# A change to a kernel

A Trainium2 kernel in raw Bass. Each change is traced through the code before it is run; then its result is given, and at the end why.

## The inputs

From the reference program:

~~~python
kernel_name = 'mk_flamingo_gated_d1_seqx_r8_9343a5'
~~~

The reference program's inputs, by name, type and shape:

~~~text
x: float32 [8, 128, 512]
ctx_4096: float32 [8, 128, 512]
mask_BxSxS2_ff1: float32 [8, 128, 128]
g_xattn: float32 [1]
g_ffn: float32 [1]
L0_xattn_wq: float32 [512, 4096]
L0_xattn_wk: float32 [512, 1024]
L0_xattn_wv: float32 [512, 1024]
L0_xattn_wo: float32 [4096, 512]
L0_ffn_W_gate: float32 [1376, 512]
L0_ffn_W_up: float32 [1376, 512]
L0_ffn_W_down: float32 [512, 1376]
~~~

## The kernel

This version passes the check below. Parts that the changes do not touch are left out, as marked.

~~~python
from contextlib import ExitStack
import concourse.bass as bass
from concourse import mybir
P = 128
F32 = mybir.dt.float32
F32R = mybir.dt.float32r
ALU = mybir.AluOpType
ACT = mybir.ActivationFunctionType
AX_X = mybir.AxisListType.X
LN_EPS = 1e-5
MASKED = -1e9
NO_BOUND = 3e38
WARM = 8
RING = 7
AHEAD = 5
# ... lines 16 to 21 stand in the diff
    ctx_t: bass.AP,
    mask: bass.AP,
# ... lines 24 to 32 left out
):
    B, S, DM = x.shape
    KC = DM // P
    G = wk.shape[0]
    HPG = wo.shape[1]
    FC = w_ffn.shape[0]
    HALF = B // 2
# ... lines 40 to 46 stand in the diff
    rope_order += [(g, half, j) for g in range(1, G) for half in range(2) for j in range(1 + HPG)]
    rope_no = {unit: n for n, unit in enumerate(rope_order)}
    def rope_units(g, b):
        if g + 1 == G:
            return []
        half, h = b // HALF, b % HALF
# ... lines 53 to 57 left out
        at = slot_of(u + AHEAD - 3)
# ... lines 59 to 62 left out
    def first_weights(u):
        g, b = slot_of(u)
        out = []
        at = slot_of(u + AHEAD - 3)
        if at:
# ... lines 68 to 70 left out
            if br >= 5 and gr + 2 < G:
                out += ([("k", gr + 2, 0)] if br == 5 else []) + [("q", gr + 2, br - 5)]
        if b in (1, 2) and g % 2 == 0 and g // 2 + 1 < PAIRS:
# ... lines 74 to 93 stand in the diff
    pool_blocks = [blk for blk in blocks if blk not in dve_blocks]
    with ExitStack() as ctx:
        def sb(name, shape, dt=F32):
            return ctx.enter_context(nc.sbuf_tensor(name, shape, dt))
        def sem(name):
            return ctx.enter_context(nc.semaphore(name))
        xn_hi = sb("xn_hi", [P, 2, KC, ROWS], F32R)
        xn_lo = sb("xn_lo", [P, 2, KC, ROWS], F32R)
        c_hi = sb("c_hi", [P, 2, KC, ROWS], F32R)
        c_lo = sb("c_lo", [P, 2, KC, ROWS], F32R)
        wq_hi = sb("wq_hi", [P, HPG, KC * P], F32R)
        wq_lo = sb("wq_lo", [P, HPG, KC * P], F32R)
        wk_hi = sb("wk_hi", [P, KC * P], F32R)
        wk_lo = sb("wk_lo", [P, KC * P], F32R)
        wv_hi = sb("wv_hi", [P, KC, 2 * P], F32R)
        wv_lo = sb("wv_lo", [P, KC, 2 * P], F32R)
        wo_hi = sb("wo_hi", [P, WO_SLOTS, DM], F32R)
        wo_lo = sb("wo_lo", [P, WO_SLOTS, DM], F32R)
        v_hi = sb("v_hi", [P, B, 2 * P], F32R)
        v_lo = sb("v_lo", [P, B, 2 * P], F32R)
        pt_hi = sb("pt_hi", [P, HPG * P], F32R)
        pt_lo = sb("pt_lo", [P, HPG * P], F32R)
        ot_hi = sb("ot_hi", [P, 2, HPG * P], F32R)
        ot_lo = sb("ot_lo", [P, 2, HPG * P], F32R)
        acc = sb("acc", [P, B, DM])
        raw = sb("raw", [P, RING, DM])
        q_rot = sb("q_rot", [P, 2, HPG, ROWS])
        k_rot = sb("k_rot", [P, 2, ROWS])
        bound = sb("bound", [P, B, S])
        tables = sb("tables", [P, 4, P])
        cos_q, sin_q, cos_k, sin_k = (tables[:, n, :] for n in range(4))
        idn = sb("idn", [P, P])
        swap = sb("swap", [P, 2, ROWS])
        rope_c = sb("rope_c", [P, 2, ROWS])
        rope_s = sb("rope_s", [P, 2, ROWS])
        prob = sb("prob", [P, 2, HPG, P])
        turned = sb("turned", [P, HPG * P])
        pt_raw = sb("pt_raw", [P, 2, HPG * P])
        nmax = sb("nmax", [P, 4, HPG])
        rsum = sb("rsum", [P, 4, HPG])
        rinv = sb("rinv", [P, 4, HPG])
# ... lines 135 to 142 left out
        gate_tanh = sb("gate_tanh", [P, 2])
        rows_first = prob[:, 0:2, :, :].rearrange("p n h k -> p n (h k)")
        rows_last = q_rot[:, 0, 0:2, :]
        p_scratch = nc.dram_tensor("p_scratch", (P_SLOTS, P, HPG * P), F32, kind="Internal").ap()
        bank = [ctx.enter_context(nc.psum_tensor(f"bank{n}", [P, 512], F32)) for n in range(8)]
        ps_rope = [bank[0], bank[1]]
        ps_v_first = [bank[2], bank[7], bank[5], bank[6]]
        ps_v = bank[2]
# ... lines 151 to 169 stand in the diff
        w_in = [sem(f"w_in{n}") for n in range(RING)]
        out_stored = sem("out_stored")
        w_hi_ok, w_lo_ok, w_lo_dve_ok = sem("w_hi_ok"), sem("w_lo_ok"), sem("w_lo_dve_ok")
        c_hi_ok, c_lo_ok, c_lo_dve_ok = sem("c_hi_ok"), sem("c_lo_ok"), sem("c_lo_dve_ok")
        ln_stats, ln_aggr, ln_var, ln_rstd, ln_shift, ln_rows = (
            sem(n) for n in ("ln_stats", "ln_aggr", "ln_var", "ln_rstd", "ln_shift", "ln_rows"))
        half_ok = sem("half_ok")
        xt_done, xn_hi_ok, xn_lo_ok = sem("xt_done"), sem("xn_hi_ok"), sem("xn_lo_ok")
        bound_cmp, bound_ok, tanh_ok = sem("bound_cmp"), sem("bound_ok"), sem("tanh_ok")
        rope_done, swap_ok, cos_ok, sin_ok, rot_ok = (
            sem(n) for n in ("rope_done", "swap_ok", "cos_ok", "sin_ok", "rot_ok"))
        v_done, v_hi_ok, v_lo_ok = sem("v_done"), sem("v_hi_ok"), sem("v_lo_ok")
        s_done, s_bound_ok, s_max_ok, exp_ok, rinv_ok, prob_ok = (
            sem(n) for n in ("s_done", "s_bound_ok", "s_max_ok", "exp_ok", "rinv_ok", "prob_ok"))
        turned_ok, pt_hi_ok, pt_lo_ok = sem("turned_ok"), sem("pt_hi_ok"), sem("pt_lo_ok")
        p_out = [sem(f"p_out{n}") for n in range(P_SLOTS)]
# ... lines 186 to 194 stand in the diff
            return ap.bitcast(F32)
        def part(t, b):
            return t[:, b // HALF, :, (b % HALF) * P:(b % HALF + 1) * P]
        def c_raw(b):
            return q_rot[:, b // HALF, b % HALF, :]
        def chunks(ap):
            return ap.rearrange("p (k r) -> p k r", k=KC)
# ... lines 202 to 209 left out
        def rotated(unit):
            g, half, j = unit
# ... lines 212 to 214 left out
        def weight(blk, hi):
            kind, n, m = blk
            if kind == "q":
                return (wq_hi if hi else wq_lo)[:, m, :]
            if kind == "k":
                return (wk_hi if hi else wk_lo)[:, :]
            if kind == "v":
# ... lines 222 to 229 stand in the diff
            return w_lo_ok, pool_blocks.index(blk) + 1
        block = ctx.enter_context(nc.Block())
        @block.sync
        def _(sp):
# ... lines 234 to 237 left out
            def load_w(blk):
                n = block_no[blk]
                kind, i, m = blk
                if n >= RING:
                    sp.wait_ge(*weight_split(blocks[n - RING]))
                if kind == "q":
                    of = wq[i, m]
                elif kind == "k":
                    of = wk[i]
                elif kind == "v":
                    of = wv[i, m]
# ... lines 249 to 255 stand in the diff
                sp.wait_ge(turned_ok, u + 1)
                if u >= P_SLOTS:
                    sp.wait_ge(p_in[n], 16 * 4 * (u // P_SLOTS))
                sp.dma_start(p_scratch[n], turned[:, :]).then_inc(p_out[n], 16)
# ... lines 260 to 306 left out
            for u in range(UNITS):
                if u + 3 < UNITS:
                    put_probs(u + 3)
                if u + 2 < UNITS:
                    for blk in slot_weights(u + 2):
# ... lines 312 to 321 stand in the diff
                store(b)
            sp.wait_ge(out_stored, 16 * B)
        @block.tensor
        def _(pe):
            def product(out_ps, lhs, rhs, first=True, last=True):
                (lh, ll), (rh, rl) = lhs, rhs
                pe.matmul(out_ps, lh, rh, start=first, stop=False)
                pe.matmul(out_ps, lh, rl, start=False, stop=False)
                return pe.matmul(out_ps, ll, rh, start=False, stop=last)
            def weights_ready(blk):
                pe.wait_ge(*weight_split(blk))
            def context_ready(b):
                if b in C_DVE:
                    pe.wait_ge(c_lo_dve_ok, C_DVE.index(b) + 1)
                else:
                    pe.wait_ge(c_lo_ok, C_POOL.index(b) + 1)
            def keep_clock(products):
                for _ in range(products):
                    pe.matmul(bank[3][:, 0:P], idn[:, :], idn[:, :], start=True, stop=True)
# ... lines 341 to 359 stand in the diff
                    context_ready(b)
                    weights_ready(("v", 0, 1))
                    if b >= 4:
                        pe.wait_ge(v_lo_ok, b - 3)
                    ps = ps_v_first[b % 4]
                else:
                    weights_ready(("v", pair, 1))
                    pe.wait_ge(v_lo_ok, n)
                    ps = ps_v
                for k in range(KC):
                    mm = product(ps[:, 0:2 * P], (part(c_hi, b)[:, k, :], part(c_lo, b)[:, k, :]),
# ... lines 371 to 406 left out
            def project_out(u):
                pe.wait_ge(ot_lo_ok, u + 1)
                if u >= 1:
                    pe.wait_ge(acc_ok, u)
                for h in range(HPG):
                    w = ("o", u // B, h)
                    weights_ready(w)
# ... lines 414 to 457 stand in the diff
                project_v(0, b)
# ... lines 459 to 491 left out
            for u in range(UNITS):
# ... lines 493 to 501 left out
                    project_rope(unit)
# ... lines 503 to 523 stand in the diff
                act.wait_ge(c_in[b], 16)
                act.activation(part(c_hi, b), chunks(c_raw(b)), ACT.Copy).then_inc(c_hi_ok, 1)
            def split_w(blk):
                n = block_no[blk]
                kind, i, m = blk
                act.wait_ge(w_in[n % RING], 16 * (n // RING + 1))
                if kind == "v" and i >= 1:
                    act.wait_ge(v_done, i * B)
                elif kind == "k" and i >= 1:
                    act.wait_ge(rope_done, rope_no[(i - 1, 1, 0)] + 1)
                elif kind == "q" and i >= 1:
                    act.wait_ge(rope_done, rope_no[(i - 1, 1, 1 + m)] + 1)
# ... lines 536 to 553 stand in the diff
            def first_row(b):
                act.wait_ge(ln_shift, b // HALF + 1)
                if b >= 2:
                    act.wait_ge(xt_done, b - 1)
                act.activation(rows_first[:, b % 2, :], acc[:, b, :], ACT.Identity,
                               bias=shift[:, b:b + 1], scale=rstd[:, b:b + 1]).then_inc(ln_rows, 1)
# ... lines 560 to 572 stand in the diff
                act.wait_ge(rope_done, n + 1)
# ... lines 574 to 576 left out
                act.activation(swap[P // 2:P, n % 2, :], ps[0:P // 2, :], ACT.Copy).then_inc(swap_ok, 1)
            def take_v(pair, b):
                n = pair * B + b
                ps = ps_v_first[b % 4] if pair == 0 else ps_v
# ... lines 581 to 590 left out
            def normalise(u):
                act.wait_ge(rinv_ok, u + 1)
                for h in range(HPG):
                    p1 = prob[:, u % 2, h, :]
                    e = act.activation(p1, p1, ACT.Copy, scale=rinv[:, u % 4, h:h + 1])
                e.then_inc(prob_ok, 1)
# ... lines 597 to 678 left out
            for u in range(UNITS):
# ... lines 680 to 683 left out
                for blk in first_weights(u):
                    split_w(blk)
                if u + AHEAD - 1 < UNITS:
# ... lines 687 to 693 stand in the diff
                if g == G - 1 and 2 <= b <= 5:
                    last_row(b - 2)
# ... lines 696 to 722 stand in the diff
                return dve.tensor_tensor(out_lo, whole, f32(hi), ALU.subtract)
            def split_c(b):
                dve.wait_ge(c_hi_ok, b + 1)
                sub(part(c_lo, b), chunks(c_raw(b)), part(c_hi, b)).then_inc(c_lo_dve_ok, 1)
            def split_w(blk):
                n = block_no[blk]
                dve.wait_ge(w_hi_ok, n + 1)
                sub(weight(blk, False), raw[:, n % RING, :], weight(blk, True)).then_inc(w_lo_dve_ok, 1)
# ... lines 731 to 739 left out
            def ln_add_eps(b0, b1, aggregated):
                dve.wait_ge(ln_aggr, aggregated)
                dve.tensor_scalar(minus_mean[:, b0:b1], meanvar[:, b0:b1, 0], -1.0, None, ALU.mult)
                dve.tensor_scalar(vareps[:, b0:b1], meanvar[:, b0:b1, 1], LN_EPS, None, ALU.add).then_inc(ln_var, 1)
            def split_xn(b, total, ps):
                dve.wait_ge(xn_hi_ok, total + 1)
# ... lines 746 to 753 stand in the diff
                if n >= 2:
                    dve.wait_ge(rot_ok, n - 1)
                dve.tensor_tensor(heads(rope_c[:, n % 2, :]), heads(ps_rope[n % 2][:, :]),
                                  over_heads(cos_k if unit[2] == 0 else cos_q), ALU.mult).then_inc(cos_ok, 1)
# ... lines 758 to 862 left out
            for u in range(UNITS):
# ... lines 864 to 877 left out
                if g % 2 == 1 and g // 2 + 1 < PAIRS:
# ... lines 879 to 906 stand in the diff
                return pool.tensor_tensor(out_lo, whole, f32(hi), ALU.subtract)
            def split_c(b):
                pool.wait_ge(c_hi_ok, b + 1)
                sub(part(c_lo, b), chunks(c_raw(b)), part(c_hi, b)).then_inc(c_lo_ok, 1)
# ... lines 911 to 917 stand in the diff
                                   ALU.pow).then_inc(ln_rstd, 1)
                pool.wait_ge(ln_rstd, count)
                pool.tensor_tensor(shift[:, b0:b1], minus_mean[:, b0:b1], rstd[:, b0:b1],
                                   ALU.mult).then_inc(ln_shift, 1)
            def ln_last(b):
                pool.wait_ge(ln_aggr, B + b + 1)
                pool.tensor_scalar(minus_mean[:, b:b + 1], meanvar[:, b:b + 1, 0], -1.0, None, ALU.mult)
                pool.tensor_scalar(vareps[:, b:b + 1], meanvar[:, b:b + 1, 1], LN_EPS, None, ALU.add).then_inc(ln_var, 1)
                ln_scale(b, b + 1, 2 + b + 1)
            def rotate(unit):
                n = rope_no[unit]
# ... lines 929 to 934 stand in the diff
            pool.memset(minus_half[:, :], -0.5).then_inc(half_ok, 1)
# ... lines 936 to 964 left out
            for u in range(UNITS):
# ... lines 966 to 981 stand in the diff
    cos, sin = np.cos(ang), np.sin(ang)
# ... lines 983 to 986 left out
def kernel(x, ctx_4096, mask_BxSxS2_ff1, g_xattn, g_ffn, L0_xattn_wq, L0_xattn_wk, L0_xattn_wv, L0_xattn_wo,
# ... lines 988 to 994 left out
    B, S, DM = x.shape
    KC, G = DM // P, wk.shape[1] // P
    HPG = wq.shape[1] // (G * P)
    F = w_gate.shape[0]
    FC = -(-F // P)
# ... lines 1000 to 1005 left out
    down = np.pad(w_down.T, ((0, pad), (0, 0))).reshape(FC, P, DM)
# ... lines 1007 to 1028 left out
~~~

## The check

Each version is built for the chip and then run in the instruction-level simulator with its race detector on. The run must end, and the outputs must be finite and agree with the reference within bounds. A version can fail by a data race, a semaphore race, a deadlock, NaN or inf, wrong values, a read of memory that it has not written, or a refusal by the build. The simulator fills memory that was never written with NaN and refuses most reads of bytes that still belong to an earlier tile.

## Change 1, to the kernel above

~~~diff
--- before.py
+++ after.py
@@ -16,6 +16,8 @@
 BLK = 32
 P_SLOTS = 4
 WO_SLOTS = 6
+AHEAD_GATE = 4
+PAST = 5
 def gated_cross_attention_block(
     nc: bass.Bass,
     x: bass.AP,
@@ -40,7 +42,6 @@
     ROWS = HALF * S
     UNITS = G * B
     PAIRS = G // 2
-    STEPS = 2 * FC
     assert S == P and ROWS == 512 and DM == 512 and HPG == 4 and B == 8 and G == 8
     rope_order = [(0, 0, 0), (0, 1, 0)]
     rope_order += [(0, half, 1 + h) for half in range(2) for h in range(HPG)]
@@ -74,20 +75,29 @@
             out += [("v", g // 2 + 1, b - 1)]
         if b in (5, 7) and g + 1 < G:
             out += [("o", g + 1, (b - 5) // 2)]
-        if 1 <= b <= 5 and g == G - 1:
-            out += [[("gate", 0, 0), ("up", 0, 0), ("gate", 1, 0), ("up", 1, 0), ("down", 0, 0)][b - 1]]
+        if 1 <= b <= 3 and g == G - 1:
+            out += [[("first", 0, 0), ("first", 1, 0), ("down", 0, 0)][b - 1]]
         return out
     def slot_weights(u):
         return first_weights(u) + later_weights(u)
-    def step_weights(t):
-        blocks = [("down", t + 1, 0)] if t + 1 < STEPS else []
-        return blocks + ([("gate", t + 2, 0), ("up", t + 2, 0)] if t + 2 < STEPS else [])
+    bridge_weights = [("first", 2, 0), ("gate", 0, 0), ("up", 0, 0), ("first", 3, 0), ("first", 4, 0)]
+    def step_weights(f):
+        out = [("gate", f + 1, 0), ("up", f + 1, 0)] if f + 1 < FC else []
+        out += [("first", f + AHEAD_GATE + 1, 0)] if f + AHEAD_GATE + 1 < FC else []
+        return out + [("down", f + 1, 0)]
+    def down_of(n):
+        if n in (FC - 1, FC):
+            return (1, 0) if n == FC - 1 else (0, FC - 1)
+        return n // FC, n % FC
+    last_weights = [("down", n, 0) for n in range(FC + 1, 2 * FC)]
     blocks = [("v", 0, 0), ("v", 0, 1), ("k", 0, 0)] + [("q", 0, h) for h in range(HPG)]
     blocks += [("o", 0, h) for h in range(HPG)] + [("k", 1, 0)] + [("q", 1, h) for h in range(HPG)]
     for u in range(UNITS):
         blocks += slot_weights(u)
-    for t in range(STEPS):
-        blocks += step_weights(t)
+    blocks += bridge_weights
+    for f in range(FC):
+        blocks += step_weights(f)
+    blocks += last_weights
     block_no = {blk: n for n, blk in enumerate(blocks)}
     assert len(block_no) == len(blocks)
     dve_blocks = [("v", 0, 0), ("v", 0, 1), ("k", 0, 0)] + [("o", 0, h) for h in range(HPG)]
@@ -151,19 +161,40 @@
         ps_s = [bank[3], bank[7]]
         ps_o, ps_wo = bank[5], bank[6]
         ps_x_first = [bank[4], bank[3]]
-        ps_x_last = [bank[0], bank[1], bank[0], bank[1], bank[3], bank[4], bank[7], bank[2]]
-        ps_gate = [bank[0], bank[1]]
-        ps_up = [bank[2], bank[7]]
-        ps_y = [bank[5], bank[6], bank[3], bank[4]]
-        FW = 3 * DM
+        ps_x_last = [bank[2], bank[4], bank[2], bank[4], bank[3], bank[7], bank[2], bank[4]]
+        ps_1 = [bank[f % 2] if f < AHEAD_GATE else bank[0] for f in range(FC)]
+        ps_7, ps_64, ps_53 = bank[1], bank[3], bank[7]
+        ps_y = [[bank[5], bank[6], bank[2], bank[4]], [bank[0], bank[1], bank[3], bank[7]]]
+        HB = 2 * P
         flat_hi = c_hi[:, :, :, :].rearrange("p a k r -> p (a k r)")
         flat_lo = c_lo[:, :, :, :].rearrange("p a k r -> p (a k r)")
-        fw_hi = [flat_hi[:, n * FW:(n + 1) * FW] for n in range(2)]
-        fw_lo = [flat_lo[:, n * FW:(n + 1) * FW] for n in range(2)]
-        silu = [rope_c[:, n, :] for n in range(2)]
-        hid = [prob[:, n, :, :].rearrange("p h k -> p (h k)") for n in range(2)]
+        SIDE = 2 * DM
+        SIDE_COLS = DM // 2 + 2 * DM
+        STORE = SIDE + 2 * SIDE_COLS
+        t23_hi = wq_hi[:, :, :].rearrange("p (t k) r -> p t k r", t=2)
+        t23_lo = wq_lo[:, :, :].rearrange("p (t k) r -> p t k r", t=2)
+        t4_hi, t4_lo = wo_hi[:, 2:4, :], wo_lo[:, 2:4, :]
+        wd_hi = wv_hi[:, :, :].rearrange("p k r -> p (k r)")
+        wd_lo = wv_lo[:, :, :].rearrange("p k r -> p (k r)")
         hid_hi = [ot_hi[:, n, :] for n in range(2)]
         hid_lo = [ot_lo[:, n, :] for n in range(2)]
+        def hidden_store(v, o, k, t, flat):
+            rows = v[:, :, :].rearrange("p (n b) r -> p n (b r)", n=4)
+            return ([rows[:, n, :] for n in range(4)] + [o[:, n, :] for n in (0, 1, 4, 5)]
+                    + [k[:, :], t[:, :], flat[:, STORE:STORE + DM]])
+        late_hi = hidden_store(v_hi, wo_hi, wk_hi, pt_hi, flat_hi)
+        late_lo = hidden_store(v_lo, wo_lo, wk_lo, pt_lo, flat_lo)
+        x_half = q_rot[:, 1, :, :]
+        x_late = q_rot[:, 0, 2:4, :]
+        t_sums = bound[:, :, :].rearrange("p b s -> p (b s)")
+        s_sums = k_rot[:, :, :].rearrange("p a r -> p (a r)")
+        p_first = [prob[:, n, :, :].rearrange("p h k -> p (h k)") for n in range(2)]
+        p_first += [pt_raw[:, 0, :], pt_raw[:, 1, :], turned[:, :]]
+        silu_early = [rope_c[:, 0, :], rope_c[:, 1, :], rope_s[:, 0, :], rope_s[:, 1, :], swap[:, 0, :]]
+        u2, u3 = swap[:, 1, :], tables[:, :, :].rearrange("p n r -> p (n r)")
+        c21, hid_early, c12, silu_late = (q_rot[:, 0, n, :] for n in range(4))
+        c22 = [q_rot[:, 1, n, :] for n in range(2)]
+        hid_late, u4 = q_rot[:, 1, 2, :], q_rot[:, 1, 3, :]
         ident_in, tables_in, mask_in, gates_in = sem("ident_in"), sem("tables_in"), sem("mask_in"), sem("gates_in")
         x_in = [sem(f"x_in{b}") for b in range(B)]
         c_in = [sem(f"c_in{b}") for b in range(B)]
@@ -186,9 +217,19 @@
         p_in = [sem(f"p_in{n}") for n in range(P_SLOTS)]
         o_done, ot_hi_ok, ot_lo_ok = sem("o_done"), sem("ot_hi_ok"), sem("ot_lo_ok")
         wo_done, acc_ok = sem("wo_done"), sem("acc_ok")
-        gate_done, up_done, dn_done = sem("gate_done"), sem("up_done"), sem("dn_done")
-        silu_ok, hid_ok, hid_hi_ok, hid_lo_ok, y_done, y_ok = (
-            sem(n) for n in ("silu_ok", "hid_ok", "hid_hi_ok", "hid_lo_ok", "y_done", "y_ok"))
+        xl_done, x_raw_ok, xh_hi_ok, xh_lo_ok = (
+            sem(n) for n in ("xl_done", "x_raw_ok", "xh_hi_ok", "xh_lo_ok"))
+        t_ok, xt_hi_ok, xt_lo_ok, t_hi_ok, t_lo_ok = (
+            sem(n) for n in ("t_ok", "xt_hi_ok", "xt_lo_ok", "t_hi_ok", "t_lo_ok"))
+        s_ok = sem("s_ok")
+        p1_done, p2_done, p3_done, p4_done, p5_done, p6_done, p7_done = (sem(f"p{n}_done") for n in range(1, 8))
+        p1_ok, u2_ok, u3_ok, u4_ok, c11_ok, c22_ok, c21_ok, c12_ok = (
+            sem(n) for n in ("p1_ok", "u2_ok", "u3_ok", "u4_ok", "c11_ok", "c22_ok", "c21_ok", "c12_ok"))
+        silu_early_ok, silu_late_ok, hid_early_ok, hid_late_ok = (
+            sem(n) for n in ("silu_early_ok", "silu_late_ok", "hid_early_ok", "hid_late_ok"))
+        hid_hi_ok, hid_lo_ok, late_hi_ok, late_lo_ok = (
+            sem(n) for n in ("hid_hi_ok", "hid_lo_ok", "late_hi_ok", "late_lo_ok"))
+        dn_done, y_done, y_ok = sem("dn_done"), sem("y_done"), sem("y_ok")
         C_DVE = (0, 2, 5)
         C_POOL = tuple(b for b in range(B) if b not in C_DVE)
         def f32(ap):
@@ -222,8 +263,13 @@
                 return (wv_hi if hi else wv_lo)[:, 2 * m:2 * m + 2, :].rearrange("p k r -> p (k r)")
             if kind == "o":
                 return (wo_hi if hi else wo_lo)[:, (n * HPG + m) % WO_SLOTS, :]
-            at = ("gate", "up", "down").index(kind) * DM
-            return (fw_hi if hi else fw_lo)[n % 2][:, at:at + DM]
+            if kind == "down":
+                return (wd_hi if hi else wd_lo)[:, n % 2 * DM:(n % 2 + 1) * DM]
+            at = {"first": n % 2 * DM, "up": SIDE + n % 2 * SIDE_COLS, "gate": SIDE + n % 2 * SIDE_COLS + HB}[kind]
+            return (flat_hi if hi else flat_lo)[:, at:at + {"first": DM, "up": HB, "gate": 2 * DM}[kind]]
+        def sum_at(f, n):
+            at = SIDE + f % 2 * SIDE_COLS + n * HB
+            return slice(at, at + HB)
         def weight_split(blk):
             if blk in dve_blocks:
                 return w_lo_dve_ok, dve_blocks.index(blk) + 1
@@ -249,7 +295,8 @@
                 elif kind == "o":
                     of = wo[i, m]
                 else:
-                    of = w_ffn[i % FC, ("gate", "up", "down").index(kind)]
+                    i = down_of(i)[1] if kind == "down" else i
+                    of = w_ffn[i, {"first": 0, "gate": 0, "up": 1, "down": 2}[kind]]
                 sp.dma_start(raw[:, n % RING, :], of).then_inc(w_in[n % RING], 16)
             def put_probs(u):
                 n = u % P_SLOTS
@@ -312,10 +359,14 @@
                         load_w(blk)
                 if u + 3 < UNITS:
                     fetch_probs(u + 3)
-            for t in range(STEPS):
-                for blk in step_weights(t):
+            for blk in bridge_weights:
+                load_w(blk)
+            for f in range(FC):
+                for blk in step_weights(f):
                     load_w(blk)
-                if t == FC + 1:
+            for n, blk in enumerate(last_weights):
+                load_w(blk)
+                if n == 4:
                     for b in range(HALF):
                         store(b)
             for b in range(HALF, B):
@@ -341,19 +392,21 @@
             def transpose_x(b, rows, ps):
                 for k in range(KC):
                     mm = pe.transpose(ps[:, k * P:(k + 1) * P], rows[:, b % 2, k * P:(k + 1) * P], idn[:, :])
-                mm.then_inc(xt_done, 1)
+                return mm
             def first_transpose_x(b):
                 pe.wait_ge(ln_rows, b + 1)
                 if b >= 2:
                     pe.wait_ge(xn_lo_ok, b - 1)
-                transpose_x(b, rows_first, ps_x_first[b % 2])
+                transpose_x(b, rows_first, ps_x_first[b % 2]).then_inc(xt_done, 1)
             def last_transpose_x(b):
                 pe.wait_ge(ln_rows, B + b + 1)
-                if b in (2, 3):
-                    pe.wait_ge(xn_lo_ok, B + b - 1)
-                elif b in (6, 7):
-                    pe.wait_ge(hid_ok, b - 4)
-                transpose_x(b, rows_last, ps_x_last[b])
+                if 2 <= b < HALF:
+                    pe.wait_ge(x_raw_ok, b - 1)
+                elif b in (HALF, HALF + 1):
+                    pe.wait_ge(exp_ok, UNITS - HALF - 1 + b)
+                elif b >= HALF + 2:
+                    pe.wait_ge(x_raw_ok, b - HALF + 1)
+                transpose_x(b, rows_last, ps_x_last[b]).then_inc(xl_done, 1)
             def project_v(pair, b):
                 n = pair * B + b
                 if pair == 0:
@@ -414,44 +467,77 @@
                     c = slice(h * P, (h + 1) * P)
                     product(ps_wo[:, :], (ot_hi[:, u % 2, c], ot_lo[:, u % 2, c]), (weight(w, True), weight(w, False)),
                             h == 0, h == HPG - 1).then_inc(wo_done, 1)
-            def gate_or_up(t, kind, ps, done):
-                weights_ready((kind, t, 0))
-                half, at = t // FC, ("gate", "up").index(kind) * DM
-                for k in range(KC):
-                    c = slice(at + k * P, at + (k + 1) * P)
-                    mm = product(ps[:, :], (fw_hi[t % 2][:, c], fw_lo[t % 2][:, c]),
-                                 (xn_hi[:, half, k, :], xn_lo[:, half, k, :]), k == 0, k == KC - 1)
-                mm.then_inc(done, 1)
-            def gate(t):
-                if t == 0 or t == FC:
-                    pe.wait_ge(xn_lo_ok, B + HALF * (t // FC + 1))
-                if t >= 2:
-                    pe.wait_ge(silu_ok, t - 1)
-                gate_or_up(t, "gate", ps_gate[t % 2], gate_done)
-            def up(t):
-                if t in (3, 4):
-                    pe.wait_ge(xn_lo_ok, B + t + 4)
-                elif t >= 2:
-                    pe.wait_ge(hid_ok, t - 1)
-                gate_or_up(t, "up", ps_up[t % 2], up_done)
-            def down(t):
-                first, last = t % FC == 0, t % FC == FC - 1
-                pe.wait_ge(hid_lo_ok, t + 1)
-                weights_ready(("down", t, 0))
-                if t == FC:
-                    pe.wait_ge(y_ok, HALF)
+            def block_product(ps, a_cols, b_of):
+                for k in range(2):
+                    c = slice(a_cols.start + k * P, a_cols.start + (k + 1) * P)
+                    mm = product(ps[:, :], (flat_hi[:, c], flat_lo[:, c]),
+                                 (b_of[0][:, k, :], b_of[1][:, k, :]), k == 0, k == 1)
+                return mm
+            b11 = xn_hi[:, 0, 0:2, :], xn_lo[:, 0, 0:2, :]
+            b21 = xn_hi[:, 0, 2:4, :], xn_lo[:, 0, 2:4, :]
+            t1 = xn_hi[:, 1, 0:2, :], xn_lo[:, 1, 0:2, :]
+            b22 = xn_hi[:, 1, 2:4, :], xn_lo[:, 1, 2:4, :]
+            t2 = t23_hi[:, 0, :, :], t23_lo[:, 0, :, :]
+            t3 = t23_hi[:, 1, :, :], t23_lo[:, 1, :, :]
+            t4 = t4_hi, t4_lo
+            def p1(f):
+                weights_ready(("first", f, 0))
+                if f == 0:
+                    pe.wait_ge(xh_lo_ok, HALF)
+                if f >= 2:
+                    pe.wait_ge(c11_ok, f - 1 if f < AHEAD_GATE else f)
+                at = f % 2 * DM
+                block_product(ps_1[f], slice(at, at + HB), b11).then_inc(p1_done, 1)
+            def p2(f):
+                pe.wait_ge(p1_ok, f + 1)
+                at = f % 2 * DM + HB
+                block_product(ps_1[f], slice(at, at + HB), b21).then_inc(p2_done, 1)
+            def p6(f):
+                weights_ready(("up", f, 0))
+                if f == 0:
+                    pe.wait_ge(t_lo_ok, 2 * HALF)
+                else:
+                    pe.wait_ge(c21_ok, f)
+                block_product(ps_64, sum_at(f, 2), t2).then_inc(p6_done, 1)
+            def p5(f):
+                if f == 0:
+                    pe.wait_ge(xt_lo_ok, HALF)
+                else:
+                    pe.wait_ge(c12_ok, f)
+                block_product(ps_53, sum_at(f, 1), t1).then_inc(p5_done, 1)
+            def p7(f):
+                if f == 0:
+                    pe.wait_ge(c11_ok, AHEAD_GATE)
+                else:
+                    pe.wait_ge(u3_ok, f)
+                block_product(ps_7, sum_at(f, 3), t3).then_inc(p7_done, 1)
+            def p4(f):
+                pe.wait_ge(u2_ok, f + 1)
+                block_product(ps_64, sum_at(f, 0), t4).then_inc(p4_done, 1)
+            def p3(f):
+                pe.wait_ge(c22_ok, f + 1)
+                block_product(ps_53, sum_at(f, 4), b22).then_inc(p3_done, 1)
+            def down(n):
+                half, f = down_of(n)
+                if half == 0:
+                    pe.wait_ge(hid_lo_ok, f + 1)
+                    h_hi, h_lo = hid_hi[f % 2], hid_lo[f % 2]
+                else:
+                    pe.wait_ge(late_lo_ok, f + 1)
+                    h_hi, h_lo = late_hi[f], late_lo[f]
+                weights_ready(("down", n, 0))
+                w = weight(("down", n, 0), True), weight(("down", n, 0), False)
+                if n == 0:
+                    pe.wait_ge(acc_ok, UNITS)
                 for r in range(HALF):
-                    if t == 0 and r == 1:
-                        pe.wait_ge(acc_ok, UNITS)
-                    if t == 0 and r >= 2:
-                        pe.wait_ge(xn_lo_ok, B + r + 3)
+                    if half == 1 and f == 0 and r >= 1:
+                        pe.wait_ge((u3_ok, c21_ok, c12_ok)[r - 1], FC)
                     c = slice(r * P, (r + 1) * P)
-                    mm = product(ps_y[r][:, :], (hid_hi[t % 2][:, c], hid_lo[t % 2][:, c]),
-                                 (fw_hi[t % 2][:, 2 * DM:], fw_lo[t % 2][:, 2 * DM:]), first, last)
-                    if last:
+                    mm = product(ps_y[half][r][:, :], (h_hi[:, c], h_lo[:, c]), w, f == 0, f == FC - 1)
+                    if f == FC - 1:
                         mm.then_inc(y_done, 1)
-                    elif r == HALF - 1:
-                        mm.then_inc(dn_done, 1)
+                if f < FC - 1:
+                    mm.then_inc(dn_done, 1)
             pe.wait_ge(ident_in, 16)
             keep_clock(WARM)
             for b in range(4):
@@ -503,21 +589,33 @@
                 if g == G - 1 and 3 <= b <= 6:
                     last_transpose_x(b - 3)
                 if g == G - 1 and b == 7:
-                    gate(0)
+                    p1(0)
             project_out(UNITS - 1)
-            up(0)
-            gate(1)
+            p1(1)
+            p2(0)
             last_transpose_x(4)
-            up(1)
+            p2(1)
             last_transpose_x(5)
-            down(0)
-            for t in range(1, STEPS):
-                if t + 1 < STEPS:
-                    gate(t + 1)
-                    up(t + 1)
-                if t <= 2:
-                    last_transpose_x(t + 5)
-                down(t)
+            p1(2)
+            last_transpose_x(6)
+            p2(2)
+            last_transpose_x(7)
+            p1(3)
+            p2(3)
+            for f in range(FC):
+                p6(f)
+                p5(f)
+                if f + AHEAD_GATE < FC:
+                    p1(f + AHEAD_GATE)
+                p7(f)
+                if f + AHEAD_GATE < FC:
+                    p2(f + AHEAD_GATE)
+                if f >= 1:
+                    down(f - 1)
+                p4(f)
+                p3(f)
+            for n in range(FC - 1, 2 * FC):
+                down(n)
         @block.scalar
         def _(act):
             def split_c(b):
@@ -536,18 +634,27 @@
                 elif kind == "o" and i * HPG + m >= WO_SLOTS:
                     before = i * HPG + m - WO_SLOTS
                     act.wait_ge(wo_done, (before // HPG * B + B - 1) * HPG + before % HPG + 1)
-                elif kind in ("gate", "up", "down") and i < 2:
+                elif kind in ("first", "up", "gate") and i < 2:
                     act.wait_ge(rope_done, rope_no[(G - 1, 1, 0)] + 1)
+                elif kind == "first":
+                    act.wait_ge(p2_done, i - 1)
+                elif kind == "up":
+                    act.wait_ge(p4_done, i - 1)
                 elif kind == "gate":
-                    act.wait_ge(gate_done, i - 1)
-                elif kind == "up":
-                    act.wait_ge(up_done, i - 1)
+                    act.wait_ge(p3_done, i - 1)
+                elif kind == "down" and i < 2:
+                    act.wait_ge(v_done, PAIRS * B)
+                elif kind == "down" and i - 2 == FC:
+                    act.wait_ge(y_done, HALF)
                 elif kind == "down":
-                    if i - 2 == FC - 1:
-                        act.wait_ge(y_done, HALF)
-                    else:
-                        act.wait_ge(dn_done, i - 1 if i - 2 < FC - 1 else i - 2)
-                act.activation(weight(blk, True), raw[:, n % RING, :], ACT.Copy).then_inc(w_hi_ok, 1)
+                    act.wait_ge(dn_done, i - 1 if i - 2 < FC else i - 2)
+                src = raw[:, n % RING, :]
+                if kind == "up":
+                    src = src[:, HB:DM]
+                elif kind == "gate":
+                    act.wait_ge(s_ok, 4 * (i + 1))
+                    src = s_sums
+                act.activation(weight(blk, True), src, ACT.Copy).then_inc(w_hi_ok, 1)
             def take_xn(b, total, ps):
                 act.wait_ge(xt_done, total + 1)
                 act.activation(part(xn_hi, b), chunks(ps[:, :]), ACT.Copy).then_inc(xn_hi_ok, 1)
@@ -560,13 +667,30 @@
             def last_row(b):
                 act.wait_ge(ln_shift, 2 + b + 1)
                 if b >= 2:
-                    act.wait_ge(xt_done, B + b - 1)
+                    act.wait_ge(xl_done, b - 1)
                 act.activation(rows_last[:, b % 2, :], acc[:, b, :], ACT.Identity,
                                bias=shift[:, b:b + 1], scale=rstd[:, b:b + 1]).then_inc(ln_rows, 1)
             def first_xn(b):
                 take_xn(b, b, ps_x_first[b % 2])
-            def last_xn(b):
-                take_xn(b, B + b, ps_x_last[b])
+            def take_x_half(b):
+                act.wait_ge(xl_done, b + 1)
+                act.activation(x_half[:, b, :], ps_x_last[b][:, :], ACT.Copy).then_inc(x_raw_ok, 1)
+                act.wait_ge(x_raw_ok, b + 1)
+                act.activation(part(xn_hi, b), chunks(x_half[:, b, :]), ACT.Copy).then_inc(xh_hi_ok, 1)
+            def take_x_late(n):
+                act.wait_ge(xl_done, HALF + n + 1)
+                if n >= 2:
+                    act.wait_ge(xt_lo_ok, n - 1)
+                act.activation(x_late[:, n % 2, :], ps_x_last[HALF + n][:, :], ACT.Copy).then_inc(x_raw_ok, 1)
+            def t_high(n):
+                c = slice(n * P, (n + 1) * P)
+                act.wait_ge(t_ok, 4 * n + 2)
+                act.activation(part(xn_hi, HALF + n), chunks(x_late[:, n % 2, :]), ACT.Copy).then_inc(xt_hi_ok, 1)
+                act.wait_ge(t_ok, 4 * n + 4)
+                act.activation(t23_hi[:, :, :, c], t_sums[:, 0:DM].rearrange("p (t k r) -> p t k r", t=2, k=2),
+                               ACT.Copy).then_inc(t_hi_ok, 1)
+                act.activation(t4_hi[:, :, c], t_sums[:, DM:DM + HB].rearrange("p (k r) -> p k r", k=2),
+                               ACT.Copy).then_inc(t_hi_ok, 1)
             def swap_halves(unit):
                 n = rope_no[unit]
                 ps = ps_rope[n % 2]
@@ -687,7 +811,7 @@
                     exponentials(u + AHEAD - 1)
                 for blk in later_weights(u):
                     split_w(blk)
-                if u + AHEAD - 1 < UNITS:
+                if u + AHEAD - 1 < UNITS - HALF:
                     normalise(u + AHEAD - 1)
                 if g % 2 == 1 and g // 2 + 1 < PAIRS:
                     take_v(g // 2 + 1, b)
@@ -696,27 +820,74 @@
                 for unit in units_in(u):
                     swap_halves(unit)
                 if g == G - 1 and 3 <= b <= 6:
-                    last_xn(b - 3)
-            for t in range(STEPS):
-                if t == 0:
-                    last_row(4)
-                    last_row(5)
-                act.wait_ge(gate_done, t + 1)
-                act.activation(silu[t % 2], ps_gate[t % 2][:, :], ACT.Silu).then_inc(silu_ok, 1)
-                if t + 1 < STEPS:
-                    split_w(("down", t + 1, 0))
-                act.wait_ge(hid_ok, t + 1)
-                act.activation(hid_hi[t % 2][:, :], hid[t % 2], ACT.Copy).then_inc(hid_hi_ok, 1)
-                if t + 2 < STEPS:
-                    split_w(("gate", t + 2, 0))
-                    split_w(("up", t + 2, 0))
-                if t == 0:
-                    last_xn(4)
-                    last_xn(5)
-                    last_row(6)
-                    last_row(7)
-                if t in (1, 2):
-                    last_xn(t + 5)
+                    take_x_half(b - 3)
+            def take_p1(f):
+                act.wait_ge(p1_done, f + 1)
+                if f >= PAST:
+                    act.wait_ge(c11_ok, f - PAST + 1)
+                    act.wait_ge(u2_ok, f - PAST + 1)
+                act.activation(p_first[f % PAST], ps_1[f][:, :], ACT.Copy).then_inc(p1_ok, 1)
+            def early_silu(f):
+                act.wait_ge(c11_ok, f + 1)
+                act.activation(silu_early[f % PAST], silu_early[f % PAST], ACT.Silu).then_inc(silu_early_ok, 1)
+            def late_silu(f):
+                act.wait_ge(c12_ok, f + 1)
+                if f >= 1:
+                    act.wait_ge(hid_late_ok, f)
+                act.activation(silu_late, c12, ACT.Silu).then_inc(silu_late_ok, 1)
+            def early_high(f):
+                act.wait_ge(hid_early_ok, f + 1)
+                if f >= 2:
+                    act.wait_ge(dn_done, f - 1)
+                act.activation(hid_hi[f % 2], hid_early, ACT.Copy).then_inc(hid_hi_ok, 1)
+            def late_high(f):
+                act.wait_ge(hid_late_ok, f + 1)
+                act.activation(late_hi[f], hid_late, ACT.Copy).then_inc(late_hi_ok, 1)
+            take_p1(0)
+            last_row(4)
+            last_row(5)
+            take_p1(1)
+            early_silu(0)
+            split_w(("first", 2, 0))
+            take_x_late(0)
+            split_w(("gate", 0, 0))
+            split_w(("up", 0, 0))
+            early_silu(1)
+            split_w(("first", 3, 0))
+            last_row(6)
+            take_x_late(1)
+            t_high(0)
+            take_p1(2)
+            last_row(7)
+            take_x_late(2)
+            t_high(1)
+            early_silu(2)
+            split_w(("first", 4, 0))
+            take_x_late(3)
+            t_high(2)
+            take_p1(3)
+            t_high(3)
+            early_silu(3)
+            for f in range(FC):
+                if f >= 1:
+                    late_silu(f - 1)
+                if f + AHEAD_GATE < FC:
+                    take_p1(f + AHEAD_GATE)
+                if f >= 1:
+                    late_high(f - 1)
+                if f + 1 < FC:
+                    split_w(("gate", f + 1, 0))
+                    split_w(("up", f + 1, 0))
+                if f + AHEAD_GATE < FC:
+                    early_silu(f + AHEAD_GATE)
+                if f + AHEAD_GATE + 1 < FC:
+                    split_w(("first", f + AHEAD_GATE + 1, 0))
+                early_high(f)
+                split_w(("down", f + 1, 0))
+            late_silu(FC - 1)
+            late_high(FC - 1)
+            for blk in last_weights:
+                split_w(blk)
         @block.vector
         def _(dve):
             def sub(out_lo, whole, hi):
@@ -746,8 +917,41 @@
                 sub(part(xn_lo, b), chunks(ps[:, :]), part(xn_hi, b)).then_inc(xn_lo_ok, 1)
             def first_xn(b):
                 split_xn(b, b, ps_x_first[b % 2])
-            def last_xn(b):
-                split_xn(b, B + b, ps_x_last[b])
+            def t_parts(n):
+                late = x_late[:, n % 2, :]
+                dve.wait_ge(x_raw_ok, HALF + n + 1)
+                if n >= 1:
+                    dve.wait_ge(t_lo_ok, 2 * n)
+                dve.tensor_tensor(t_sums[:, HB:DM], late[:, HB:DM], late[:, 0:HB], ALU.subtract).then_inc(t_ok, 1)
+                dve.wait_ge(t_ok, 4 * n + 1)
+                dve.tensor_tensor(late[:, 0:HB], late[:, 0:HB], x_half[:, n, 0:HB], ALU.subtract).then_inc(t_ok, 1)
+                dve.wait_ge(t_ok, 4 * n + 2)
+                dve.tensor_tensor(t_sums[:, 0:HB], late[:, HB:DM], late[:, 0:HB], ALU.subtract).then_inc(t_ok, 1)
+                dve.wait_ge(t_ok, 4 * n + 3)
+                dve.tensor_tensor(t_sums[:, DM:DM + HB], x_half[:, n, HB:DM], t_sums[:, 0:HB],
+                                  ALU.subtract).then_inc(t_ok, 1)
+            def t_low(n):
+                c = slice(n * P, (n + 1) * P)
+                dve.wait_ge(t_hi_ok, 2 * n + 1)
+                sub(t23_lo[:, :, :, c], t_sums[:, 0:DM].rearrange("p (t k r) -> p t k r", t=2, k=2),
+                    t23_hi[:, :, :, c]).then_inc(t_lo_ok, 1)
+                dve.wait_ge(t_hi_ok, 2 * n + 2)
+                sub(t4_lo[:, :, c], t_sums[:, DM:DM + HB].rearrange("p (k r) -> p k r", k=2),
+                    t4_hi[:, :, c]).then_inc(t_lo_ok, 1)
+            def weight_sums(f):
+                up, gate = block_no[("up", f, 0)], block_no[("gate", f, 0)]
+                dve.wait_ge(w_in[up % RING], 16 * (up // RING + 1))
+                dve.wait_ge(w_in[gate % RING], 16 * (gate // RING + 1))
+                if f >= 1:
+                    dve.wait_ge(*weight_split(("gate", f - 1, 0)))
+                u, g = raw[:, up % RING, :], raw[:, gate % RING, :]
+                s1, s2, s3, s4 = (s_sums[:, n * HB:(n + 1) * HB] for n in range(4))
+                dve.tensor_tensor(s1, u[:, 0:HB], u[:, HB:DM], ALU.add).then_inc(s_ok, 1)
+                dve.tensor_tensor(s3, g[:, 0:HB], u[:, 0:HB], ALU.subtract).then_inc(s_ok, 1)
+                dve.wait_ge(s_ok, 4 * f + 1)
+                dve.tensor_tensor(s2, s1, g[:, 0:HB], ALU.subtract).then_inc(s_ok, 1)
+                dve.wait_ge(s_ok, 4 * f + 3)
+                dve.tensor_tensor(s4, g[:, HB:DM], s2, ALU.subtract).then_inc(s_ok, 1)
             def rope_cos(unit):
                 n = rope_no[unit]
                 dve.wait_ge(swap_ok, n + 1)
@@ -879,28 +1083,100 @@
                     split_v(g // 2 + 1, b)
                 for unit in units_in(u):
                     rotate(unit)
-                if g == G - 1 and 3 <= b <= 6:
-                    last_xn(b - 3)
+            def early_gate(f):
+                dve.wait_ge(p2_done, f + 1)
+                if f >= PAST:
+                    dve.wait_ge(hid_early_ok, f - PAST + 1)
+                dve.tensor_tensor(silu_early[f % PAST], ps_1[f][:, :], p_first[f % PAST], ALU.add).then_inc(c11_ok, 1)
+            def second_u(f):
+                dve.wait_ge(p6_done, f + 1)
+                if f >= 1:
+                    dve.wait_ge(u3_ok, f)
+                dve.tensor_tensor(u2, ps_64[:, :], p_first[f % PAST], ALU.add).then_inc(u2_ok, 1)
+            def fourth_u(f):
+                dve.wait_ge(u2_ok, f + 1)
+                dve.wait_ge(p5_done, f + 1)
+                if f >= 1:
+                    dve.wait_ge(c12_ok, f)
+                dve.tensor_tensor(u4, ps_53[:, :], u2, ALU.add).then_inc(u4_ok, 1)
+            def third_u(f):
+                dve.wait_ge(p7_done, f + 1)
+                if f >= 1:
+                    dve.wait_ge(c21_ok, f)
+                dve.tensor_tensor(u3, ps_7[:, :], u2, ALU.add).then_inc(u3_ok, 1)
+            def late_up(f):
+                dve.wait_ge(u3_ok, f + 1)
+                if f >= 2:
+                    dve.wait_ge(hid_late_ok, f - 1)
+                dve.tensor_tensor(c22[f % 2], ps_53[:, :], u3, ALU.add).then_inc(c22_ok, 1)
+            def early_hidden(f):
+                dve.wait_ge(p4_done, f + 1)
+                if f >= 1:
+                    dve.wait_ge(hid_early_ok, f)
+                dve.tensor_tensor(c21, ps_64[:, :], u3, ALU.add).then_inc(c21_ok, 1)
+                dve.wait_ge(silu_early_ok, f + 1)
+                dve.wait_ge(c21_ok, f + 1)
+                if f >= 1:
+                    dve.wait_ge(hid_lo_ok, f)
+                dve.tensor_tensor(hid_early, c21, silu_early[f % PAST], ALU.mult).then_inc(hid_early_ok, 1)
+            def early_low(f):
+                dve.wait_ge(hid_hi_ok, f + 1)
+                sub(hid_lo[f % 2], hid_early, hid_hi[f % 2]).then_inc(hid_lo_ok, 1)
+            def late_gate(f):
+                dve.wait_ge(p3_done, f + 1)
+                dve.wait_ge(u4_ok, f + 1)
+                if f >= 1:
+                    dve.wait_ge(silu_late_ok, f)
+                dve.tensor_tensor(c12, ps_53[:, :], u4, ALU.add).then_inc(c12_ok, 1)
+            def late_hidden(f):
+                dve.wait_ge(silu_late_ok, f + 1)
+                dve.wait_ge(c22_ok, f + 1)
+                if f >= 1:
+                    dve.wait_ge(late_lo_ok, f)
+                dve.tensor_tensor(hid_late, silu_late, c22[f % 2], ALU.mult).then_inc(hid_late_ok, 1)
+            def late_low(f):
+                dve.wait_ge(late_hi_ok, f + 1)
+                sub(late_lo[f], hid_late, late_hi[f]).then_inc(late_lo_ok, 1)
+            def add_y(b):
+                dve.wait_ge(y_done, b + 1)
+                dve.scalar_tensor_tensor(out=acc[:, b, :], in0=ps_y[b // HALF][b % HALF][:, :], scalar=gate_tanh[:, 1:2],
+                                         in1=acc[:, b, :], op0=ALU.mult, op1=ALU.add).then_inc(y_ok, 1)
             add_out(UNITS - 1)
             ln_stat(B - 1, 2 * B - 1)
             ln_moments(B - 1, 2 * B - 1)
-            for t in range(STEPS):
-                dve.wait_ge(silu_ok, t + 1)
-                dve.wait_ge(up_done, t + 1)
-                dve.tensor_tensor(hid[t % 2], ps_up[t % 2][:, :], silu[t % 2], ALU.mult).then_inc(hid_ok, 1)
-                dve.wait_ge(hid_hi_ok, t + 1)
-                sub(hid_lo[t % 2][:, :], hid[t % 2], hid_hi[t % 2][:, :]).then_inc(hid_lo_ok, 1)
-                if t == 0:
-                    last_xn(4)
-                    last_xn(5)
-                if t in (1, 2):
-                    last_xn(t + 5)
-                if t % FC == FC - 1:
-                    for r in range(HALF):
-                        b = t // FC * HALF + r
-                        dve.wait_ge(y_done, b + 1)
-                        dve.scalar_tensor_tensor(out=acc[:, b, :], in0=ps_y[r][:, :], scalar=gate_tanh[:, 1:2],
-                                                 in1=acc[:, b, :], op0=ALU.mult, op1=ALU.add).then_inc(y_ok, 1)
+            early_gate(0)
+            weight_sums(0)
+            t_parts(0)
+            early_gate(1)
+            t_low(0)
+            t_parts(1)
+            t_low(1)
+            t_parts(2)
+            early_gate(2)
+            t_low(2)
+            t_parts(3)
+            t_low(3)
+            early_gate(3)
+            for f in range(FC):
+                second_u(f)
+                fourth_u(f)
+                if f >= 1:
+                    late_hidden(f - 1)
+                if f + 1 < FC:
+                    weight_sums(f + 1)
+                if f >= 1:
+                    late_low(f - 1)
+                third_u(f)
+                late_up(f)
+                if f + AHEAD_GATE < FC:
+                    early_gate(f + AHEAD_GATE)
+                early_hidden(f)
+                late_gate(f)
+                early_low(f)
+            late_hidden(FC - 1)
+            late_low(FC - 1)
+            for b in range(B):
+                add_y(b)
         @block.gpsimd
         def _(pool):
             def sub(out_lo, whole, hi):
@@ -911,7 +1187,8 @@
             def split_w(blk):
                 n = block_no[blk]
                 pool.wait_ge(w_hi_ok, n + 1)
-                sub(weight(blk, False), raw[:, n % RING, :], weight(blk, True)).then_inc(w_lo_ok, 1)
+                src = {"up": raw[:, n % RING, HB:DM], "gate": s_sums}.get(blk[0], raw[:, n % RING, :])
+                sub(weight(blk, False), src, weight(blk, True)).then_inc(w_lo_ok, 1)
             def ln_scale(b0, b1, count):
                 pool.wait_ge(ln_var, count)
                 pool.tensor_tensor(rstd[:, b0:b1], vareps[:, b0:b1], minus_half[:, b0:b1],
@@ -929,6 +1206,17 @@
                 pool.wait_ge(cos_ok, n + 1)
                 pool.wait_ge(sin_ok, n + 1)
                 pool.tensor_tensor(rotated(unit), rope_c[:, n % 2, :], rope_s[:, n % 2, :], ALU.add).then_inc(rot_ok, 1)
+            def normalise(u):
+                pool.wait_ge(rinv_ok, u + 1)
+                p4 = prob[:, u % 2, :, :]
+                pool.tensor_tensor(p4, p4, rinv[:, u % 4, :].unsqueeze(2).broadcast_to([P, HPG, P]),
+                                   ALU.mult).then_inc(prob_ok, 1)
+            def x_half_low(b):
+                pool.wait_ge(xh_hi_ok, b + 1)
+                sub(part(xn_lo, b), chunks(x_half[:, b, :]), part(xn_hi, b)).then_inc(xh_lo_ok, 1)
+            def xt_low(n):
+                pool.wait_ge(xt_hi_ok, n + 1)
+                sub(part(xn_lo, HALF + n), chunks(x_late[:, n % 2, :]), part(xn_hi, HALF + n)).then_inc(xt_lo_ok, 1)
             def split_probs(u):
                 pool.wait_ge(pt_hi_ok, u + 1)
                 sub(pt_lo[:, :], pt_raw[:, u % 2, :], pt_hi[:, :]).then_inc(pt_lo_ok, 1)
@@ -966,16 +1254,31 @@
                 g, b = slot_of(u)
                 if u + 1 < UNITS:
                     split_probs(u + 1)
+                if UNITS - HALF <= u + AHEAD - 1 < UNITS:
+                    normalise(u + AHEAD - 1)
                 for blk in slot_weights(u):
                     split_w(blk)
                 if g == G - 1 and b >= 1:
                     ln_last(b - 1)
                 for unit in units_in(u):
                     rotate(unit)
+                if g == G - 1 and 3 <= b <= 6:
+                    x_half_low(b - 3)
             ln_last(B - 1)
-            for t in range(STEPS):
-                for blk in step_weights(t):
+            split_w(("first", 2, 0))
+            split_w(("gate", 0, 0))
+            split_w(("up", 0, 0))
+            split_w(("first", 3, 0))
+            xt_low(0)
+            xt_low(1)
+            split_w(("first", 4, 0))
+            xt_low(2)
+            xt_low(3)
+            for f in range(FC):
+                for blk in step_weights(f):
                     split_w(blk)
+            for blk in last_weights:
+                split_w(blk)
 def rope_tables(n_rows, dim, np):
     inv_freq = 1.0 / np.float32(10000.0) ** (np.arange(0, dim, 2, dtype=np.float32) / np.float32(dim))
     ang = np.arange(n_rows, dtype=np.float32)[:, None] * inv_freq[None, :].astype(np.float32)
~~~

### Trace

1. Hunks in order.
   - Constants: `AHEAD_GATE = 4` and `PAST = 5` are added and `STEPS` is removed. The weight order is rebuilt with "first", "gate", "up" and "down" blocks.
   - PSUM: `ps_x_last`, `ps_1`, `ps_7`, `ps_64`, `ps_53` and `ps_y` reassign banks 0-7.
   - SBUF aliases: `wq`, `wo[2:4]`, `wv`, `v`, `wk`, `pt`, `c`, `q_rot`, `bound`, `k_rot`, `prob`, `pt_raw`, `turned`, `rope_*`, `swap` and `tables` get second uses.
   - New semaphores, `weight` layout, `load_w` source and store position.
   - TensorE gets a seven-product scheme, ScalarE and VectorE its splits and sums, GpSimd the last four `normalise` calls and the low parts.

2. Algebra. With A11, A12 the gate halves and A21, A22 the up halves, `weight_sums` gives S1=A21+A22, S3=A11-A21, S2=S1-A11, S4=A12-S2. `t_parts` gives T3=B22-B12, T1=B12-B11, T2=B22-T1 and B21-T2, the negated T4. Hence `c21` = U3 + P4 has the right sign. `sum_at` n=0..4 is A22, S1, S2, S3, S4; p6 uses 2 with `t2`, p5 1 with `t1`, p7 3 with `t3`, p4 0 with `t4`, p3 4 with `b22`. This is the Winograd form, and c11, c12, c21, c22 come out correctly.

3. Sizes. `flat_hi` has 2*4*512 = 4096 columns. SIDE=1024, SIDE_COLS=1280, STORE=3584, and STORE+512=4096 fits exactly. `hidden_store` has 4+4+2+1 = 11 rows, so FC may be at most 11; FC's defining input is in left-out lines. Rows of `wo` 0, 1, 4, 5 are units 28..31 mod 6, and slots 2, 3 (units 26, 27) are dead after g=6, so `t4` is free.

4. Does the block order match the counters? `w_hi_ok` waits `n + 1`, so ScalarE must follow `blocks`. Bridge: first2, gate0, up0, first3, first4 on both ScalarE and GpSimd. Each f: gate f+1, up f+1, first f+5, down f+1 on both. With FC=11, f=10 gives down 11 only, then 12..21. p6 waits only for "up", but gate precedes up on both queues, so the later count covers it.

5. Raw ring. `load_w` reuses a slot after the low split of `blocks[n - RING]`. VectorE also reads raw up and gate; gate's high split waits `s_ok` 4*(i+1), gate's low part follows it, and up's low part follows gate's. VectorE's reads are therefore finished before release. `s_sums` is rewritten only after `weight_split(("gate", f-1, 0))`.

6. Bank reuse in the transposes. b=2 (bank 2) waits `x_raw_ok` 1, b=3 (bank 4) waits 2, b=6 waits 3 and b=7 waits 4: each is the read of the bank's earlier tenant. b=4 (bank 3) and b=5 (bank 7) wait `exp_ok` 63 and 64, and project_out(63), issued earlier on TensorE, already depends on those scores being consumed.

7. Banks in the loop. p1(2) waits c11_ok 1, p1(3) 2, p1(4) 4, p1(5) 5. p7(0) into bank 1 waits c11_ok 4. p4 waits u2_ok; p3 waits c22_ok, behind which fourth_u has run in VectorE's queue. The late group's r=1..3 wait u3_ok, c21_ok, c12_ok at 11. r=0 in bank 0 has no wait: is early_gate(10) done? It sits in VectorE iteration 6, and p3(10) waited c22_ok 11. The Trainium skill's PSUM page says each `first_mm` clears one bank's bits only, and the two y groups are in different banks.

8. Down counts. n=0..9 raise `dn_done` to 10, n=10 is (1,0) and makes 11, n=11 is (0,10) with `y_done` 4, n=12 makes 12. Split of down 12 waits 11, down 13 waits `y_done` 4, down 14 waits 12. All three name the previous tenant of the slot. `early_high(10)` waits 9, matching down(8).

9. x_late reuse. take_x_late(2) waits `xt_lo_ok` 1, but VectorE's third sum also reads x_late. ScalarE ran t_high(0), waiting `t_ok` 4, before take_x_late(2), and t_high(1) before take_x_late(3). `t_parts(n)` waits `t_lo_ok` 2n before overwriting `t_sums`.

10. Aliases in `q_rot`. x_half (half 1) is written from slot 59 after `xl_done`, raised by a transpose at the end of the TensorE slot. Exponentials(63) belong to slot 59 on ScalarE, so the scores must precede; their exact line is left out. c21 and hid_early replace rows_last after xl_done 8; c12 and silu_late replace x_late after p5(0)'s `xt_lo_ok` 4; c22, hid_late and u4 replace x_half after `xh_lo_ok` 4 and `t_lo_ok` 8.

11. Prob storage. take_p1(5) waits c11_ok 1 and u2_ok 1, both readers of p_first[0]. take_p1(2..4) overwrite pt_raw and turned, whose readers lead to project_out(63), ahead of p1(1) on TensorE. silu_early reuse waits hid_early_ok f-4.

12. `prob_ok` now has two incrementing engines. ScalarE raises 1..60, GpSimd 61..64. Can 61 come first? GpSimd waits rinv_ok 61, which needs exponentials(60), behind normalise(59) on ScalarE's queue. The Trainium skill's PSUM page calls that queue strict FIFO. The multiply reads SBUF only, with a broadcast operand, legal on GpSimd.

13. Deadlock in the bridge. ScalarE: take_p1(1) needs p1(1), before any transpose. gate0 needs weight_sums(0), after early_gate(0), needing p2(0). early_silu(1) needs early_gate(1), after t_parts(0), which has take_x_late(0). t_high(0) needs t_parts(0). take_x_late(2) needs xt_low(0), after GpSimd's first3, already split. t_high(1) needs t_parts(1), after t_low(0). first4 needs p2_done 3. Every wait is met by earlier work.

14. Deadlock in the loop. For f=1, p2(5) needs take_p1(5), after late_silu(0), needing c12_ok 1 from VectorE f=0. late_low(0) needs late_high(0), after take_p1(5). gate2 needs s_ok 12 and p3_done 1. down(0) needs hid_lo_ok 1 from f=0. In f=10, down(11) needs dn_done 10 from down(9). SP's stores wait for y_ok after down 16's load; y_ok needs late_high(10), ahead of the last splits on ScalarE.

15. Forecast. No fault is met. The riskiest new access is the bank 0 write of the late y group without its own wait, closed by `pe.wait_ge(c22_ok, f + 1)` in p3. What remains open are left-out lines only, so a pass is expected.

Verdict before the run: it passes the check (chance of passing: 80 in 100).

### Result

The version passed the check.

## Why change 1 passed

A near version failed with a data race:

~~~text
RaceCondition: Single-core race (core 0)
WRITE(raw) without proper synchronization with prior op READ(raw) which is DVE instruction #634, but this WRITE is only synchronized with DVE instructions through #632. The current op is SDMA packets on HWDGE queue of SP (qSPDynamicHW) engines 0,1,2,3,4,5,6,7,8,9,10,11,12,13,14,15 (#431 on engine 0).
Prior Instruction I-8769 : DVE TensorTensor out=[dt.float32@k_rot_set+512:[[1024, 128], [1, 256]]] in=[dt.float32@raw_set+512:[[3584, 128], [1, 256]], dt.float32@raw_set:[[3584, 128], [1, 256]]] op=AluOpType.subtract  update:S[s_ok]++1
[cut]
~~~

From that version to this one (the hunks that bear on the fault; 5 others are left out):

~~~diff
--- before.py
+++ after.py
@@ -81,7 +81,7 @@
     def slot_weights(u):
         return first_weights(u) + later_weights(u)
-    bridge_weights = [("first", 2, 0), ("up", 0, 0), ("gate", 0, 0), ("first", 3, 0), ("first", 4, 0)]
+    bridge_weights = [("first", 2, 0), ("gate", 0, 0), ("up", 0, 0), ("first", 3, 0), ("first", 4, 0)]
     def step_weights(f):
-        out = [("up", f + 1, 0), ("gate", f + 1, 0)] if f + 1 < FC else []
+        out = [("gate", f + 1, 0), ("up", f + 1, 0)] if f + 1 < FC else []
         out += [("first", f + AHEAD_GATE + 1, 0)] if f + AHEAD_GATE + 1 < FC else []
         return out + [("down", f + 1, 0)]
@@ -849,6 +851,6 @@
             split_w(("first", 2, 0))
             take_x_late(0)
+            split_w(("gate", 0, 0))
             split_w(("up", 0, 0))
-            split_w(("gate", 0, 0))
             early_silu(1)
             split_w(("first", 3, 0))
@@ -870,19 +872,15 @@
                 if f >= 1:
                     late_silu(f - 1)
-                for blk in step_weights(f):
-                    if blk[0] == "up":
-                        split_w(blk)
+                if f + AHEAD_GATE < FC:
+                    take_p1(f + AHEAD_GATE)
                 if f >= 1:
                     late_high(f - 1)
-                if f + AHEAD_GATE < FC:
-                    take_p1(f + AHEAD_GATE)
-                for blk in step_weights(f):
-                    if blk[0] == "gate":
-                        split_w(blk)
+                if f + 1 < FC:
+                    split_w(("gate", f + 1, 0))
+                    split_w(("up", f + 1, 0))
                 if f + AHEAD_GATE < FC:
                     early_silu(f + AHEAD_GATE)
-                for blk in step_weights(f):
-                    if blk[0] == "first":
-                        split_w(blk)
+                if f + AHEAD_GATE + 1 < FC:
+                    split_w(("first", f + AHEAD_GATE + 1, 0))
                 early_high(f)
                 split_w(("down", f + 1, 0))
@@ -1271,6 +1267,6 @@
             ln_last(B - 1)
             split_w(("first", 2, 0))
+            split_w(("gate", 0, 0))
             split_w(("up", 0, 0))
-            split_w(("gate", 0, 0))
             split_w(("first", 3, 0))
             xt_low(0)
~~~

The place most easily broken is the raw ring. `weight_sums` makes VectorE a further reader of the "up" slot, besides ScalarE and GpSimd: s1 and s3 take halves of `u`, and s2, s3 and s4 take halves of `g`, while `load_w` refills a slot after only `weight_split(blocks[n - RING])`, the low split of that block. No VectorE count is in that wait.

What keeps it right is the order gate, then up, on ScalarE and GpSimd. Gate's high split has `act.wait_ge(s_ok, 4 * (i + 1))`, so all four sums are complete. Up's high split is queued behind it, and up's low part waits its own later `w_hi_ok` count. A released up slot therefore implies finished sums. The gate slot is covered by the same wait directly.

The near version listed up before gate in `bridge_weights`, `step_weights` and both engines' split sequences. Up's high and low splits then needed no `s_ok`, so its slot could be refilled while VectorE still read it. The message names that pair: a VectorE subtract writing k_rot+512, which is s3 (`n * HB` with n = 2), with inputs at raw+512 (gate) and raw+0 (up), against SP's DMA into `raw`, synchronised only through #632 while the read is #634. The deciding rule, that a slot is refilled only after every reader has finished, comes from the code and the message.

On a chip. No chip run of this version is shown, and a pass in the simulator leaves that open.

The trace in hindsight. Step 5 decided it: it names VectorE as a raw reader, finds `s_ok` 4*(i+1) in gate's high split, and notes that up's low part follows gate's. That is the ordering the near version lacked. Recounted: 1024 + 2*1280 = 3584, `exp_ok` 63 and 64, `dn_done` 11 then 12, and down 16 as the fifth of the last weights all agree.

Steps 4, 7, 8 and 14 take FC as 11, which `FC = -(-F // P)` gives with F = 1376. Step 10 leans on score lines that are left out. The pass settles that doubt for the simulated run. Step 15 named bank 0 as the riskiest access, while the near version broke on `raw`.

To carry over. When a change gives a ring slot another reading engine, check that the release wait implies that reader's completion, and whether it does so only through the order in which blocks are split.
